# A change to a kernel

A Trainium2 kernel in raw Bass. Each change is traced through the code before it is run; then its result is given, and at the end why.

## The inputs

The reference program's inputs, by name, type and shape:

~~~text
x: float32 [4096, 256]
adj: float32 [4096, 4096]
L0_gnn_W: float32 [256, 256]
L0_gnn_b: float32 [256]
L1_gnn_W: float32 [256, 256]
~~~

## The kernel

This version passes the check below.

~~~python
from contextlib import ExitStack
import concourse.bass as bass
from concourse import mybir
P = 128
N = 4096
F = 256
T = N // P
PAIRS = T // 2
GT = 8
GROUPS = T // GT
SLOTS = GT // 2
KS = 8
CS = 4
KT = F // P
HALF = N // 2
BITS = 32
G = F + 2
F32 = mybir.dt.float32
F32R = mybir.dt.float32r
BF16 = mybir.dt.bfloat16
I32 = mybir.dt.int32
U8 = mybir.dt.uint8
U16 = mybir.dt.uint16
U32 = mybir.dt.uint32
ALU = mybir.AluOpType
ACT = mybir.ActivationFunctionType
LN_EPS = 1e-5
EPS = 1e-10
ATANH_MAX = 0.99999988079071044921875
SERIES_BELOW = 0.25
SERIES = [1.0 / (2 * n + 1) for n in range(9)]
def adj_resnorm(nc, x, adj, w0, bias, w1, out):
    x_rows = x.rearrange("(k w c) f -> w k (c f)", k=KS, c=CS)
    out_rows = out.rearrange("(k w c) f -> k w (c f)", k=KS, c=CS)
    adj_rows = adj.rearrange("(k w c) j -> k c w j", k=KS, c=CS)
    with ExitStack() as ctx:
        def sb(name, shape, dt):
            return ctx.enter_context(nc.sbuf_tensor(name, shape, dt))
        def psum(name, shape, dt):
            return ctx.enter_context(nc.psum_tensor(name, shape, dt))
        def sem(name):
            return ctx.enter_context(nc.semaphore(name))
        feats = sb("feats", [P, T, 2, G], F32R)
        bits = sb("bits", [P, 2, N], U16)
        nodes = sb("nodes", [P, T, F], F32)
        wide = sb("wide", [P, T * G], F32)
        planes = sb("planes", [P, BITS, 2 * P], U16)
        pass0 = sb("pass0", [P, BITS * 2 * P], U16)
        ones_zeros = sb("ones_zeros", [P, 2, BITS, P], F32R)
        w0_sb = sb("w0_sb", [P, KT, F], F32)
        w1_sb = sb("w1_sb", [P, KT, F], F32)
        bias_sb = sb("bias_sb", [P, F], F32)
        ident = sb("ident", [P, P], F32)
        ones_bf = sb("ones_bf", [P, 1], BF16)
        junk = sb("junk", [P, F], F32)
        junk2 = sb("junk2", [P, F], F32)
        stats = sb("stats", [P, GT, 6], F32)
        moments = sb("moments", [P, GT, 2], F32)
        rows_of = {n: sb(n, [P, T], F32) for n in (
            "inv_deg", "mean", "var", "rstd0", "ratio", "mx_ss", "nom_ss", "u_ss")}
        small = {n: sb(n, [P, T], F32) for n in (
            "half", "neg_half", "rstd", "x_norm", "v0", "v1", "v2", "v3", "arg", "fun", "atanh", "gamma1", "scale",
            "ss", "den", "alpha", "mx_norm", "inv_den", "coef", "length", "warm")}
        below = sb("below", [P, T], U32)
        mask = pass0[:, 0:N].bitcast(U8).rearrange("p (b j) -> p b j", b=2)
        mask_words = pass0[:, 0:N].bitcast(I32).rearrange("p (b j) -> p b j", b=2)
        colsum = pass0[:, N:N + N // 2].bitcast(I32)
        colsum_bytes = pass0[:, N:N + N // 2].bitcast(U8)
        fold4 = pass0[:, 6144:7168].bitcast(I32)
        fold2 = pass0[:, 7168:7680].bitcast(I32)
        packed = pass0[:, 7680:8192].bitcast(I32).rearrange("p (b j) -> p b j", b=2)
        packed_f32 = pass0[:, 7680:8192].bitcast(F32).rearrange("p (b j) -> p b j", b=2)
        planes_of = [planes[:, :, :], pass0[:, :].rearrange("p (s i) -> p s i", s=BITS)]
        scratch = planes[:, :, :].rearrange("p b i -> p (b i)")
        xT = scratch[:, 0:2 * 2 * F].bitcast(F32).rearrange("p (b f) -> p b f", b=2)
        hid = scratch[:, 4 * F:8 * F].bitcast(F32).rearrange("p (b f) -> p b f", b=2)
        x_ring = nodes[:, 0:2 * CS, :]
        counts = pass0[:, 0:N].bitcast(BF16)
        x1_ring = pass0[:, 0:N].bitcast(F32).rearrange("p (b f) -> p b f", b=GT)
        x1T = pass0[:, 6144:7168].bitcast(F32).rearrange("p (b f) -> p b f", b=2)
        chunks = wide[:, 0:4 * HALF].rearrange("p (q j) -> p q j", q=4)
        x_again = wide[:, 0:T * F].rearrange("p (t f) -> p t f", t=T)
        mx = x_again
        sums = wide[:, :].rearrange("p (t g) -> p t g", t=T)
        p_rows = psum("p_rows", [P, 2, 512], F32)
        p_dense = psum("p_dense", [P, 2, 512], F32)
        p_bits = psum("p_bits", [P, 512], F32)
        p_sums = psum("p_sums", [P, 2, 512], F32)
        p_deg = psum("p_deg", [P, 512], F32)
        w_landed = sem("w_landed")
        x_landed = [sem(f"x_landed{i}") for i in range(2)]
        xa_landed = sem("xa_landed")
        adj_landed = [sem(f"adj_landed{i}") for i in range(4)]
        const_ready = sem("const_ready")
        x_transposed = sem("x_transposed")
        xT_stored = sem("xT_stored")
        dense_done = sem("dense_done")
        split_step = sem("split_step")
        chunk_masked = sem("chunk_masked")
        fold_step = sem("fold_step")
        packed_ready = sem("packed_ready")
        bytes_counted = sem("bytes_counted")
        bits_transposed = sem("bits_transposed")
        bits_stored = sem("bits_stored")
        unpacked = sem("unpacked")
        converted = sem("converted")
        product_done = sem("product_done")
        sums_stored = sem("sums_stored")
        counts_ready = sem("counts_ready")
        deg_done = sem("deg_done")
        wait_passed = sem("wait_passed")
        x1_ready = sem("x1_ready")
        mx_stored = sem("mx_stored")
        feats_ready = sem("feats_ready")
        nom_ss_done = sem("nom_ss_done")
        hid_ready = sem("hid_ready")
        hi_done = sem("hi_done")
        step = sem("step")
        square_arg = sem("square_arg")
        pow_arg = sem("pow_arg")
        pow_done = sem("pow_done")
        act_arg = sem("act_arg")
        act_done = sem("act_done")
        warmed = sem("warmed")
        u_ss_done = sem("u_ss_done")
        rows_out = sem("rows_out")
        out_stored = sem("out_stored")
        block = ctx.enter_context(nc.Block())
        @block.sync
        def _(sp):
            sp.dma_start(w0_sb[:, :, :], w0.rearrange("(k p) n -> p k n", p=P)).then_inc(w_landed, 16)
            sp.dma_start(bias_sb[:, :], bias.rearrange("(a n) -> a n", a=1).broadcast_to((P, F))).then_inc(w_landed, 16)
            sp.dma_start(w1_sb[:, :, :], w1.rearrange("(k p) n -> p k n", p=P)).then_inc(w_landed, 16)
            with sp.Fori(0, KS) as k:
                for c in range(CS):
                    for h in range(2):
                        q = 2 * (c % 2) + h
                        sp.wait_ge(chunk_masked, 2 * CS * k + 2 * c + h + 1)
                        sp.dma_start(chunks[:, q, :], adj_rows[bass.ds(k, 1), c, :, h * HALF:(h + 1) * HALF])\
                            .then_inc(adj_landed[q], 16)
            sp.wait_ge(chunk_masked, 4 + 2 * T)
            sp.dma_start(x_again.rearrange("p (k c) f -> p k (c f)", c=CS), x_rows).then_inc(xa_landed, 16)
            with sp.Fori(0, GROUPS) as g:
                for h in range(2):
                    k = 2 * g + h
                    sp.wait_ge(rows_out, k + 1)
                    sp.dma_start(out_rows[bass.ds(k, 1), :, :],
                                 nodes[:, bass.ds(CS * k, CS), :].rearrange("p c f -> p (c f)"))\
                        .then_inc(out_stored, 16)
            sp.wait_ge(out_stored, 16 * KS)
        @block.gpsimd
        def _(pool):
            pool.memset(ident[:, :], 0.0).then_inc(const_ready, 1)
            pool.wait_ge(const_ready, 1)
            pool.affine_select(out=ident[:, :], in_=ident[:, :], compare_op=ALU.not_equal, fill=1.0, base=0,
                               pattern=[[-1, P]], channel_multiplier=1).then_inc(const_ready, 1)
            pool.memset(ones_bf[:, :], 1.0).then_inc(const_ready, 1)
            pool.memset(small["half"][:, :], 0.5)
            pool.memset(small["neg_half"][:, :], -0.5)
            pool.memset(colsum, 0)
            pool.memset(feats[:, :, 0, F + 1:G].bitcast(F32), 1.0)
            pool.memset(feats[:, :, 1, F + 1:G].bitcast(F32), 0.0).then_inc(const_ready, 1)
            pool.wait_ge(const_ready, 4)
            pool.sem_inc(bytes_counted, 2)
            with pool.Fori(0, PAIRS) as v:
                for b in range(2):
                    pool.wait_ge(chunk_masked, 4 + 4 * v + 2 * b + 2)
                    pool.wait_ge(bytes_counted, 2 + 2 * v + b)
                    pool.tensor_tensor(colsum, colsum, mask_words[:, b, :], ALU.add)\
                        .then_inc(bytes_counted, 1)
            def power(n, exponent, width):
                pool.wait_ge(pow_arg, n + 1)
                pool.tensor_tensor(small["v1"][:, 0:width], small["v0"][:, 0:width], exponent[:, 0:width], ALU.pow)\
                    .then_inc(pow_done, 1)
            with pool.Fori(0, GROUPS) as q:
                power(q, small["neg_half"], GT)
            power(GROUPS, small["half"], T)
            with pool.Fori(0, GROUPS) as q:
                power(GROUPS + 1 + q, small["half"], GT)
            with pool.Fori(0, GROUPS) as g:
                power(2 * GROUPS + 1 + 3 * g, small["half"], 2 * GT)
                power(2 * GROUPS + 1 + 3 * g + 1, small["half"], GT)
                power(2 * GROUPS + 1 + 3 * g + 2, small["neg_half"], GT)
        @block.scalar
        def _(act):
            def load_x(k, par):
                act.dma_start(x_ring[:, par * CS:(par + 1) * CS, :].rearrange("p c f -> p (c f)"),
                              x_rows[:, bass.ds(k, 1), :]).then_inc(x_landed[par], 16)
            act.sem_inc(nom_ss_done, 1)
            act.sem_inc(u_ss_done, 1)
            act.sem_inc(warmed, 1)
            act.sem_inc(mx_stored, 4)
            load_x(0, 0)
            load_x(1, 1)
            def store_xT(n, b, dst=xT):
                act.wait_ge(x_transposed, n + 1)
                act.wait_ge(dense_done, n + 1)
                act.activation(dst[:, b, :], p_rows[:, b, 0:F], ACT.Copy).then_inc(xT_stored, 1)
            def high_part(n, b):
                act.wait_ge(hid_ready, 2 + n + 1)
                act.activation(feats[:, bass.ds(n, 1), 0, 0:F], hid[:, b, :], ACT.Copy).then_inc(hi_done, 1)
            def chunk(kk, last):
                for par in range(2):
                    for c in range(CS):
                        n = 8 * kk + 4 * par + c
                        if not (last and par == 1 and c == CS - 1):
                            store_xT(n + 1, (c + 1) % 2)
                        high_part(n, c % 2)
                        if c == CS - 2 and not last:
                            act.wait_ge(x_landed[par], 16 * (kk + 1))
                            load_x(2 * kk + 2 + par, par)
            def store_bits(v):
                act.wait_ge(bits_transposed, 2 + 2 * v + 2)
                act.activation(bits[:, :, bass.ds(2 * P * v, 2 * P)],
                               p_bits[:, 0:2 * P].bitcast(U16).rearrange("p (i h) -> p h i", h=2),
                               ACT.Copy).then_inc(bits_stored, 1)
            store_xT(0, 0)
            with act.Fori(0, KS // 4) as kk:
                chunk(kk, False)
            store_bits(0)
            for kk in range(KS // 4, KS // 2):
                chunk(kk, kk == KS // 2 - 1)
            def convert(v, b, buf=0):
                act.wait_ge(unpacked, v + 1)
                act.wait_ge(product_done, 2 * v + b + 1)
                act.activation(ones_zeros[:, b, :, :], planes_of[buf][:, :, b * P:(b + 1) * P], ACT.Copy)\
                    .then_inc(converted, 1)
            def store_sums(n, dst, src):
                act.wait_ge(product_done, 2 + n + 1)
                act.activation(dst, src, ACT.Copy).then_inc(sums_stored, 1)
            def store0(s, b):
                store_sums(2 * s + b, nodes[:, bass.ds(2 * s + b, 1), :], p_sums[:, b, 0:F])
            def store1(s, b):
                act.wait_ge(product_done, 2 + T + 2 * s + b + 1)
                act.wait_ge(nom_ss_done, 2 * s + b + 1)
                act.activation(junk[:, :], p_sums[:, b, 0:F], ACT.Square,
                               accum_out=rows_of["nom_ss"][:, bass.ds(2 * s + b, 1)]).then_inc(nom_ss_done, 1)
                act.wait_ge(nom_ss_done, 2 * s + b + 2)
                store_sums(T + 2 * s + b, sums[:, bass.ds(2 * s + b, 1), :], p_sums[:, b, 0:G])
            convert(0, 0)
            with act.Fori(0, PAIRS - 1) as s:
                convert(s, 1)
                store_bits(s + 1)
                convert(s + 1, 0)
                store0(s, 0)
                store0(s, 1)
            convert(PAIRS - 1, 1)
            store0(PAIRS - 1, 0)
            store0(PAIRS - 1, 1)
            def function(n, which, following, width=GT):
                act.wait_ge(act_arg, n + 1)
                act.activation(small["fun"][:, 0:width], small["arg"][:, 0:width], which).then_inc(act_done, 1)
                act.wait_ge(warmed, n + 1)
                act.activation(small["warm"][:, 0:1], small["half"][:, 0:1], following).then_inc(warmed, 1)
            def rows_of_group(q, n, which, after, last=False):
                for i in range(GT):
                    t = GT * q + i
                    b = i % 2
                    if not (last and i == GT - 1):
                        store_xT(T + t + 1, (b + 1) % 2, x1T)
                    act.wait_ge(dense_done, 2 + T + t + 1)
                    act.activation(mx[:, bass.ds(t, 1), :], p_dense[:, b, 0:F], ACT.Copy).then_inc(mx_stored, 1)
                    act.wait_ge(mx_stored, 4 + 2 * t)
                    act.activation(junk[:, :], p_dense[:, b, 0:F], ACT.Square,
                                   accum_out=rows_of["mx_ss"][:, bass.ds(t, 1)]).then_inc(mx_stored, 1)
                    if i == after:
                        function(n, which, ACT.Tanh, T if which == ACT.Ln else GT)
            store_xT(T, 0, x1T)
            rows_of_group(0, 0, ACT.Ln, 5)
            with act.Fori(1, GROUPS - 1) as q:
                rows_of_group(q, q, ACT.Tanh, 3)
            rows_of_group(GROUPS - 1, GROUPS - 1, ACT.Tanh, 3, last=True)
            convert(PAIRS, 0)
            function(GROUPS, ACT.Tanh, ACT.Ln)
            convert(PAIRS, 1)
            def functions(g, piece):
                base = 1 + GROUPS + 4 * g
                if piece == 0:
                    function(base, ACT.Ln, ACT.Tanh)
                    function(base + 1, ACT.Tanh, ACT.Ln)
                if piece == 1:
                    function(base + 2, ACT.Ln, ACT.Tanh)
                if piece == 2:
                    act.wait_ge(square_arg, g + 1)
                    for i in range(GT):
                        t = GT * g + i
                        act.wait_ge(u_ss_done, t + 1)
                        act.activation(junk2[:, :], sums[:, bass.ds(t, 1), 0:F], ACT.Square,
                                       accum_out=rows_of["u_ss"][:, bass.ds(t, 1)]).then_inc(u_ss_done, 1)
                    function(base + 3, ACT.Tanh, ACT.Ln)
            def products(g, with_functions=True, first=False, last=False):
                for slot in range(SLOTS):
                    s = SLOTS * g + slot
                    if not (first and slot == 0):
                        convert(PAIRS + s, 1, slot % 2)
                    if with_functions and slot > 0:
                        functions(g - 1, slot - 1)
                    if not (last and slot == SLOTS - 1):
                        convert(PAIRS + s + 1, 0, (slot + 1) % 2)
                    store1(s, 0)
                    store1(s, 1)
            products(0, False, first=True)
            with act.Fori(1, GROUPS - 1) as g:
                products(g)
            products(GROUPS - 1, last=True)
            for piece in range(SLOTS - 1):
                functions(GROUPS - 1, piece)
        @block.tensor
        def _(pe):
            pe.sem_inc(dense_done, 2)
            pe.sem_inc(bits_transposed, 2)
            pe.sem_inc(product_done, 2)
            pe.wait_ge(const_ready, 4)
            pe.wait_ge(w_landed, 48)
            def transpose_rows(rows, b):
                for k in range(KT):
                    last = pe.transpose(p_rows[:, b, k * P:(k + 1) * P], rows[:, k * P:(k + 1) * P], ident[:, :])
                last.then_inc(x_transposed, 1)
            def dense(n, b, rows_T, w):
                pe.wait_ge(xT_stored, n + 1)
                for k in range(KT):
                    last = pe.matmul(p_dense[:, b, 0:F], rows_T[:, b, k * P:(k + 1) * P], w[:, k, :],
                                     start=(k == 0), stop=(k == KT - 1))
                last.then_inc(dense_done, 1)
            def features(kk, last=False):
                for c in range(2 * CS):
                    if c % CS == CS - 1 and not (last and c > CS):
                        nxt = (c + 1) // CS % 2
                        pe.wait_ge(x_landed[nxt], 16 * (kk + (2 if nxt == 0 else 1)))
                    if not (last and c == 2 * CS - 1):
                        transpose_rows(x_ring[:, (c + 1) % (2 * CS), :], (c + 1) % 2)
                    pe.wait_ge(hid_ready, 2 * CS * kk + c + 1)
                    dense(2 * CS * kk + c, c % 2, xT, w0_sb)
            def transpose_bits(v):
                pe.wait_ge(packed_ready, 2 * v + 2)
                pe.wait_ge(bits_stored, v + 1)
                for b in range(2):
                    pe.transpose(p_bits[:, b * P:(b + 1) * P], packed_f32[:, b, :], ident[:, :])\
                        .then_inc(bits_transposed, 1)
            pe.wait_ge(x_landed[0], 16)
            transpose_rows(x_ring[:, 0, :], 0)
            with pe.Fori(0, KS // 4) as kk:
                features(kk)
            transpose_bits(0)
            for kk in range(KS // 4, KS // 2):
                features(kk, last=kk == KS // 2 - 1)
            def product_part(b, width, tiles):
                for t in tiles:
                    plane = 8 * (t % CS) + t // CS
                    for part in range(2):
                        last = pe.matmul(p_sums[:, b, 0:width], ones_zeros[:, b, plane, :],
                                         feats[:, t, part, 0:width],
                                         start=(t == 0 and part == 0),
                                         stop=(t == T - 1 and part == 1))
                return last
            def product(n, b, width):
                pe.wait_ge(converted, n + 1)
                pe.wait_ge(sums_stored, n + 1)
                product_part(b, width, range(T)).then_inc(product_done, 1)
            pe.wait_ge(split_step, 2 + T)
            with pe.Fori(0, PAIRS - 2) as s:
                transpose_bits(s + 1)
                for b in range(2):
                    product(2 * s + b, b, F)
            transpose_bits(PAIRS - 1)
            product(T - 4, 0, F)
            pe.wait_ge(counts_ready, 1)
            by_tile = counts.rearrange("p (k w c) -> p k w c", k=KS, c=CS)
            for k in range(KS):
                for c in range(CS):
                    last = pe.matmul(p_deg[:, CS * k + c:CS * k + c + 1], by_tile[:, k, :, c], ones_bf[:, :],
                                     start=True, stop=True)
            last.then_inc(deg_done, 1)
            product(T - 3, 1, F)
            product(T - 2, 0, F)
            product(T - 1, 1, F)
            def x1_dense(q, last=False):
                for i in range(GT):
                    t = GT * q + i
                    if not (last and i == GT - 1):
                        pe.wait_ge(x1_ready, t + 2)
                        transpose_rows(x1_ring[:, (i + 1) % GT, :], (i + 1) % 2)
                    pe.wait_ge(mx_stored, 2 * t + 2)
                    dense(T + t, i % 2, x1T, w1_sb)
            pe.wait_ge(x1_ready, 1)
            transpose_rows(x1_ring[:, 0, :], 0)
            with pe.Fori(0, GROUPS - 1) as q:
                x1_dense(q)
            x1_dense(GROUPS - 1, last=True)
            for b in range(2):
                pe.wait_ge(converted, T + b + 1)
                pe.wait_ge(sums_stored, T + b + 1)
                pe.wait_ge(feats_ready, T - GT)
                product_part(b, G, range(0, T - GT))
            pe.wait_ge(feats_ready, T)
            for b in range(2):
                product_part(b, G, range(T - GT, T)).then_inc(product_done, 1)
            with pe.Fori(1, PAIRS) as s:
                for b in range(2):
                    product(T + 2 * s + b, b, G)
        @block.vector
        def _(dve):
            dve.sem_inc(chunk_masked, 4)
            dve.sem_inc(hid_ready, 2)
            dve.sem_inc(split_step, 2)
            dve.sem_inc(bits_stored, 1)
            dve.sem_inc(sums_stored, 2)
            dve.wait_ge(w_landed, 48)
            def split(n, b):
                lo = feats[:, bass.ds(n, 1), 1, 0:F]
                hi = feats[:, bass.ds(n, 1), 0, 0:F]
                dve.wait_ge(hi_done, n + 1)
                dve.tensor_tensor(lo, hid[:, b, :], hi.bitcast(F32), ALU.subtract).then_inc(split_step, 1)
            def hidden(n, b):
                dve.wait_ge(dense_done, 2 + n + 1)
                dve.wait_ge(split_step, n + 1)
                dve.tensor_tensor(hid[:, b, :], p_dense[:, b, 0:F], bias_sb[:, :], ALU.add).then_inc(hid_ready, 1)
            def mask_half(v, b, h):
                if h == 0:
                    dve.wait_ge(bytes_counted, 2 * v + b + 1)
                dve.wait_ge(adj_landed[2 * b + h], 16 * (v + 1))
                dve.tensor_scalar(mask[:, b, h * HALF:(h + 1) * HALF], chunks[:, 2 * b + h, :], 0.0, None,
                                  ALU.not_equal).then_inc(chunk_masked, 1)
            def fold(v, b):
                n = 2 * v + b
                words = mask_words[:, b, :]
                dve.wait_ge(chunk_masked, 4 + 2 * n + 2)
                dve.scalar_tensor_tensor(out=fold4, in0=words[:, 512:1024], scalar=4, in1=words[:, 0:512],
                                         op0=ALU.logical_shift_left, op1=ALU.bitwise_or).then_inc(fold_step, 1)
                dve.wait_ge(fold_step, 2 * n + 1)
                dve.scalar_tensor_tensor(out=fold2, in0=fold4[:, 256:512], scalar=2, in1=fold4[:, 0:256],
                                         op0=ALU.logical_shift_left, op1=ALU.bitwise_or).then_inc(fold_step, 1)
                dve.wait_ge(fold_step, 2 * n + 2)
                dve.wait_ge(bits_transposed, n + 1)
                dve.scalar_tensor_tensor(out=packed[:, b, :], in0=fold2[:, 128:256], scalar=1, in1=fold2[:, 0:128],
                                         op0=ALU.logical_shift_left, op1=ALU.bitwise_or).then_inc(packed_ready, 1)
            def pack(v, b):
                mask_half(v, b, 0)
                mask_half(v, b, 1)
                fold(v, b)
            def unpack(v, rows):
                dve.wait_ge(bits_stored, 1 + v + 1)
                unpack_rows(v, rows)
            def unpack_rows(v, rows, buf=0, ahead=1):
                if not isinstance(v, int) or v > 0:
                    dve.wait_ge(converted, 2 * (v - ahead + 1))
                for h in range(2):
                    for s in range(16):
                        last = dve.tensor_scalar(planes_of[buf][:, 16 * h + s, :], bits[:, h, rows], s, 1,
                                                 ALU.logical_shift_right, ALU.bitwise_and)
                last.then_inc(unpacked, 1)
            with dve.Fori(0, 2) as v:
                hidden(T // 2 * v, 0)
                for i in range(T // 2):
                    n = T // 2 * v + i
                    if i < T // 2 - 1:
                        hidden(n + 1, (i + 1) % 2)
                    split(n, i % 2)
                    if i % 8 == 1:
                        mask_half(v, i // 8, 0)
                    if i % 8 == 4:
                        mask_half(v, i // 8, 1)
                    if i % 8 == 6:
                        fold(v, i // 8)
            dve.wait_ge(split_step, 2 + T)
            unpack(0, bass.ds(0, 2 * P))
            with dve.Fori(0, PAIRS - 2) as s:
                pack(s + 2, 0)
                unpack(s + 1, bass.ds(2 * P * (s + 1), 2 * P))
                pack(s + 2, 1)
            dve.wait_ge(bytes_counted, 2 + T)
            dve.tensor_copy(counts, colsum_bytes).then_inc(counts_ready, 1)
            unpack(PAIRS - 1, bass.ds(2 * P * (PAIRS - 1), 2 * P))
            class Steps:
                base, made = 0, 0
            def link(ins):
                Steps.made += 1
                ins.then_inc(step, 1)
                dve.wait_ge(step, Steps.base + Steps.made)
            def settle():
                dve.sem_inc(wait_passed, 1)
            class Asked:
                pow, act = 0, 0
            class Rows:
                width = T
            def sm(n):
                return small[n][:, 0:Rows.width]
            def ts(dst, a, s1, s2, op0, op1=None):
                if op1 is None:
                    link(dve.tensor_scalar(sm(dst), sm(a), s1, None, op0))
                else:
                    link(dve.tensor_scalar(sm(dst), sm(a), s1, s2, op0, op1))
            def tt(dst, a, b, op=ALU.mult):
                link(dve.tensor_tensor(sm(dst), sm(a), sm(b), op))
            def recip(dst, a):
                link(dve.reciprocal(sm(dst), sm(a)))
            def power():
                dve.sem_inc(pow_arg, 1)
                Asked.pow += 1
                dve.wait_ge(pow_done, Asked.pow)
                settle()
            def ask_function():
                dve.sem_inc(act_arg, 1)
                Asked.act += 1
            def await_function():
                dve.wait_ge(act_done, Asked.act)
                settle()
            def norm_of(dst, sum_of_squares):
                ts("v0", sum_of_squares, EPS * EPS, None, ALU.max)
                power()
                link(dve.tensor_copy(sm(dst), sm("v1")))
            def norm_from(dst, factor, length):
                tt("v2", factor, length)
                link(dve.scalar_tensor_tensor(out=sm("v2"), in0=sm("v2"), scalar=-1.0, in1=sm("v2"), op0=ALU.mult,
                                              op1=ALU.max))
                ts(dst, "v2", EPS, None, ALU.max)
            def atanh_of(a):
                ts("v1", a, ATANH_MAX, None, ALU.min)
                ts("v2", "v1", -1.0, 1.0, ALU.mult, ALU.add)
                ts("v3", "v1", 1.0, None, ALU.add)
                recip("v2", "v2")
                tt("arg", "v3", "v2")
                ask_function()
                tt("v2", "v1", "v1")
                ts("v3", "v2", SERIES[-1], None, ALU.mult)
                for c in SERIES[-2:0:-1]:
                    link(dve.scalar_tensor_tensor(out=sm("v3"), in0=sm("v3"), scalar=c, in1=sm("v2"), op0=ALU.add,
                                                  op1=ALU.mult))
                link(dve.scalar_tensor_tensor(out=sm("v3"), in0=sm("v3"), scalar=SERIES[0], in1=sm("v1"), op0=ALU.add,
                                              op1=ALU.mult))
                link(dve.tensor_scalar(below[:, 0:Rows.width], sm("v1"), SERIES_BELOW, None, ALU.is_lt))
                await_function()
                ts("atanh", "fun", 0.5, None, ALU.mult)
                settle()
                link(dve.copy_predicated(sm("atanh"), below[:, 0:Rows.width], sm("v3")))
            def row(t):
                return nodes[:, bass.ds(t, 1), :].rearrange("p a f -> p (a f)")
            def stats_of(q, residual):
                for i in range(GT):
                    last = residual(GT * q + i)
                link(last)
                settle()
                for i in range(GT):
                    last = dve.bn_stats(stats[:, i, :], row(GT * q + i))
                link(last)
                settle()
                for i in range(GT):
                    last = dve.bn_aggr(moments[:, i, :], stats[:, i, :])
                link(last)
            dve.wait_ge(deg_done, 1)
            link(dve.reciprocal(rows_of["inv_deg"][:, :], p_deg[:, 0:T]))
            dve.wait_ge(xa_landed, 16)
            def residual0(g):
                dve.wait_ge(sums_stored, 2 + GT * (g + 1))
                stats_of(g, lambda t: dve.scalar_tensor_tensor(
                    out=row(t), in0=row(t), scalar=rows_of["inv_deg"][:, bass.ds(t, 1)],
                    in1=x_again[:, bass.ds(t, 1), :].rearrange("p a f -> p (a f)"), op0=ALU.mult, op1=ALU.add))
                link(dve.tensor_scalar(sm("v0"), moments[:, :, 1], LN_EPS, None, ALU.add))
                dve.sem_inc(pow_arg, 1)
                Asked.pow += 1
                group = bass.ds(GT * g, GT)
                dve.tensor_copy(rows_of["mean"][:, group], moments[:, :, 0])
                link(dve.tensor_copy(rows_of["var"][:, group], moments[:, :, 1]))
            def deviations(g):
                dve.wait_ge(pow_done, Asked.pow)
                settle()
                link(dve.tensor_copy(rows_of["rstd0"][:, bass.ds(GT * g, GT)], sm("v1")))
            def x1_row(t, dst):
                return dve.tensor_scalar(dst, row(t), rows_of["mean"][:, bass.ds(t, 1)],
                                         rows_of["rstd0"][:, bass.ds(t, 1)], ALU.subtract, ALU.mult)
            def x1_rows(q, half):
                if not (isinstance(q, int) and q == 0):
                    dve.wait_ge(x_transposed, T + GT * (q - 1) + (half + 1) * GT // 2)
                    settle()
                for i in range(half * GT // 2, (half + 1) * GT // 2):
                    x1_row(GT * q + i, x1_ring[:, i, :]).then_inc(x1_ready, 1)
            def x1_lengths():
                link(dve.tensor_tensor(sm("v2"), rows_of["var"][:, :], rows_of["rstd0"][:, :], ALU.mult))
                link(dve.scalar_tensor_tensor(out=sm("v2"), in0=sm("v2"), scalar=float(F), in1=rows_of["rstd0"][:, :],
                                              op0=ALU.mult, op1=ALU.mult))
                norm_of("x_norm", "v2")
                atanh_of("x_norm")
                recip("v1", "x_norm")
                link(dve.tensor_tensor(rows_of["ratio"][:, :], sm("v1"), sm("atanh"), ALU.mult))
            def weigh(q, between=lambda: None):
                group = bass.ds(GT * q, GT)
                dve.wait_ge(mx_stored, 4 + 2 * GT * (q + 1))
                settle()
                link(dve.tensor_copy(sm("ss"), rows_of["mx_ss"][:, group]))
                norm_of("mx_norm", "ss")
                link(dve.tensor_tensor(sm("arg"), sm("mx_norm"), rows_of["ratio"][:, group], ALU.mult))
                ask_function()
                ts("v2", "mx_norm", EPS, None, ALU.is_gt)
                recip("v1", "mx_norm")
                tt("v2", "v1", "v2")
                await_function()
                tt("v1", "fun", "v2")
                tt("v2", "v1", "v1")
                tt("v2", "v2", "ss")
                ts("v2", "v2", -1.0, 1.0, ALU.mult, ALU.add)
                recip("v2", "v2")
                ts("v2", "v2", 2.0, 1e-15, ALU.mult, ALU.max)
                tt("scale", "v1", "v2")
                between()
                for i in range(GT):
                    last = dve.tensor_scalar(feats[:, bass.ds(GT * q + i, 1), 0, 0:F], mx[:, bass.ds(GT * q + i, 1), :],
                                             small["scale"][:, i:i + 1], None, ALU.mult)
                link(last)
                ts("gamma1", "v2", 1.0, None, ALU.subtract)
                link(dve.tensor_scalar(feats[:, group, 0, F], sm("gamma1"), 1.0, None, ALU.mult))
                link(dve.tensor_tensor(feats[:, group, 1, F], sm("gamma1"), feats[:, group, 0, F].bitcast(F32),
                                       ALU.subtract))
                for i in range(GT):
                    t = GT * q + i
                    dve.scalar_tensor_tensor(
                        out=feats[:, bass.ds(t, 1), 1, 0:F], in0=mx[:, bass.ds(t, 1), :],
                        scalar=small["scale"][:, i:i + 1], in1=feats[:, bass.ds(t, 1), 0, 0:F].bitcast(F32),
                        op0=ALU.mult, op1=ALU.subtract).then_inc(feats_ready, 1)
            def in_loop(body, first, end, steps, powers, functions):
                base, pows, acts = Steps.base + Steps.made, Asked.pow, Asked.act
                with dve.Fori(first, end) as q:
                    Steps.base, Steps.made = base + steps * (q - first), 0
                    Asked.pow, Asked.act = pows + powers * (q - first), acts + functions * (q - first)
                    body(q)
                    assert Steps.made <= steps, Steps.made
                    if Steps.made < steps:
                        dve.sem_inc(step, steps - Steps.made)
                turns = end - first
                Steps.base, Steps.made = base + steps * turns, 0
                Asked.pow, Asked.act = pows + powers * turns, acts + functions * turns
            Rows.width = GT
            residual0(0)
            deviations(0)
            x1_rows(0, 0)
            x1_rows(0, 1)
            for g in range(1, GROUPS):
                residual0(g)
                deviations(g)
            x1_rows(1, 0)
            Rows.width = T
            x1_lengths()
            Rows.width = GT
            x1_rows(1, 1)
            unpack_rows(PAIRS, bass.ds(0, 2 * P))
            def turn(q):
                weigh(q, lambda: x1_rows(q + 2, 0))
                x1_rows(q + 2, 1)
            in_loop(turn, 0, GROUPS - 2, 24, 1, 1)
            weigh(GROUPS - 2)
            weigh(GROUPS - 1)
            def midpoint(g):
                dve.wait_ge(sums_stored, 2 + T + GT * (g + 1))
                dve.wait_ge(nom_ss_done, 1 + GT * (g + 1))
                settle()
                group = bass.ds(GT * g, GT)
                dve.tensor_copy(sm("ss"), rows_of["nom_ss"][:, group])
                dve.tensor_copy(sm("alpha"), sums[:, group, F + 1])
                link(dve.tensor_copy(sm("den"), sums[:, group, F]))
                ts("v0", "den", 0.0, None, ALU.is_ge)
                ts("v0", "v0", 2.0, -1.0, ALU.mult, ALU.add)
                link(dve.scalar_tensor_tensor(out=sm("v1"), in0=sm("den"), scalar=-1.0, in1=sm("den"), op0=ALU.mult,
                                              op1=ALU.max))
                ts("v1", "v1", EPS, None, ALU.max)
                tt("v1", "v1", "v0")
                recip("inv_den", "v1")
                tt("v2", "inv_den", "inv_den")
                tt("v2", "v2", "ss")
                ts("v2", "v2", -1.0, 1.0, ALU.mult, ALU.add)
                ts("v0", "v2", EPS, None, ALU.max)
                link(dve.tensor_scalar(small["v0"][:, GT:2 * GT], sm("ss"), 1e-38, None, ALU.max))
                power()
                link(dve.tensor_copy(sm("length"), small["v1"][:, GT:2 * GT]))
                ts("v1", "v1", 1.0, None, ALU.add)
                recip("v1", "v1")
                tt("coef", "inv_den", "v1")
                norm_from("x_norm", "coef", "length")
                atanh_of("x_norm")
                tt("arg", "atanh", "alpha")
                ask_function()
                recip("v1", "x_norm")
                tt("coef", "coef", "v1")
                await_function()
                tt("coef", "coef", "fun")
            def rectified(g):
                norm_from("x_norm", "coef", "length")
                atanh_of("x_norm")
                recip("v1", "x_norm")
                tt("v1", "v1", "atanh")
                tt("coef", "coef", "v1")
                for i in range(GT):
                    nom = sums[:, bass.ds(GT * g + i, 1), 0:F]
                    last = dve.tensor_scalar(nom, nom, small["coef"][:, i:i + 1], 0.0, ALU.mult, ALU.max)
                last.then_inc(square_arg, 1)
            def mapped(g):
                dve.wait_ge(u_ss_done, 1 + GT * (g + 1))
                settle()
                link(dve.tensor_copy(sm("v2"), rows_of["u_ss"][:, bass.ds(GT * g, GT)]))
                norm_of("arg", "v2")
                ask_function()
                recip("v2", "arg")
                await_function()
                tt("coef", "fun", "v2")
                stats_of(g, residual_of(g))
                link(dve.tensor_scalar(sm("v0"), moments[:, :, 1], LN_EPS, None, ALU.add))
                power()
                link(dve.tensor_copy(sm("rstd"), sm("v1")))
            def residual_of(g):
                turns = iter(range(GT))
                return lambda t: dve.scalar_tensor_tensor(
                    out=row(t), in0=sums[:, bass.ds(t, 1), 0:F].rearrange("p a f -> p (a f)"),
                    scalar=small["coef"][:, (i := next(turns)):i + 1], in1=row(t), op0=ALU.mult, op1=ALU.add)
            def last_norm(g):
                for i in range(GT):
                    last = dve.tensor_scalar(row(GT * g + i), row(GT * g + i), moments[:, i, 0:1],
                                             small["rstd"][:, i:i + 1], ALU.subtract, ALU.mult)
                    if i % CS == CS - 1:
                        last.then_inc(rows_out, 1)
            pieces = [midpoint, rectified, mapped, last_norm]
            def unpack_for(g, slot):
                s = SLOTS * g + slot + 2
                unpack_rows(PAIRS + s, bass.ds(2 * P * s, 2 * P), slot % 2, 2)
            def group_turn(g, last=False):
                for slot in range(SLOTS):
                    if not (last and slot >= SLOTS - 2):
                        unpack_for(g, slot)
                    pieces[slot](g - 1)
            unpack_rows(PAIRS + 1, bass.ds(2 * P, 2 * P), 1, 2)
            for slot in range(SLOTS):
                unpack_for(0, slot)
                for i in range(GT):
                    last = x1_row(GT * slot + i, row(GT * slot + i))
            link(last)
            in_loop(group_turn, 1, GROUPS - 1, 96, 3, 4)
            group_turn(GROUPS - 1, last=True)
            for piece in pieces:
                piece(GROUPS - 1)
_INS = ["x", "adj", "L0_gnn_W", "L0_gnn_b", "L1_gnn_W"]
def kernel(**inputs):
    import numpy as _np
    import concourse.bacc as _bacc
    from concourse import mybir as _mybir
    from concourse.bass_utils import run_bass_kernel_spmd as _run
    nc = _bacc.Bacc("TRN2", target_bir_lowering=False, num_devices=1, dynamic_dma_scratch_size=512)
    arrays, args = {}, []
    for name in _INS:
        a = _np.ascontiguousarray(inputs[name])
        arrays[f"in_{name}_dram"] = a
        args.append(nc.dram_tensor(f"in_{name}_dram", a.shape, _mybir.dt.from_np(a.dtype), kind="ExternalInput").ap())
    args.append(nc.dram_tensor("out_0_dram", (N, F), F32, kind="ExternalOutput").ap())
    adj_resnorm(nc, *args)
    r = _run(nc, [arrays], core_ids=[0])
    return r.results[0]["out_0_dram"]
~~~

## The check

Each version is built for the chip and then run in the instruction-level simulator with its race detector on. The run must end, and the outputs must be finite and agree with the reference within bounds. A version can fail by a data race, a semaphore race, a deadlock, NaN or inf, wrong values, a read of memory that it has not written, or a refusal by the build. The simulator fills memory that was never written with NaN and refuses most reads of bytes that still belong to an earlier tile.

## Change 1, to the kernel above

~~~diff
--- before.py
+++ after.py
@@ -57,10 +57,10 @@
         stats = sb("stats", [P, GT, 6], F32)
         moments = sb("moments", [P, GT, 2], F32)
         rows_of = {n: sb(n, [P, T], F32) for n in (
-            "inv_deg", "mean", "var", "rstd0", "ratio", "mx_ss", "nom_ss", "u_ss")}
+            "inv_deg", "mean", "rstd0", "length0", "ratio", "mx_ss", "nom_ss", "u_ss")}
         small = {n: sb(n, [P, T], F32) for n in (
             "half", "neg_half", "rstd", "x_norm", "v0", "v1", "v2", "v3", "arg", "fun", "atanh", "gamma1", "scale",
-            "ss", "den", "alpha", "mx_norm", "inv_den", "coef", "length", "warm")}
+            "ss", "den", "alpha", "mx_norm", "inv_den", "coef", "length", "warm", "exponents")}
         below = sb("below", [P, T], U32)
         mask = pass0[:, 0:N].bitcast(U8).rearrange("p (b j) -> p b j", b=2)
         mask_words = pass0[:, 0:N].bitcast(I32).rearrange("p (b j) -> p b j", b=2)
@@ -157,6 +157,8 @@
             pool.memset(ones_bf[:, :], 1.0).then_inc(const_ready, 1)
             pool.memset(small["half"][:, :], 0.5)
             pool.memset(small["neg_half"][:, :], -0.5)
+            pool.memset(small["exponents"][:, 0:GT], -0.5)
+            pool.memset(small["exponents"][:, GT:2 * GT], 0.5)
             pool.memset(colsum, 0)
             pool.memset(feats[:, :, 0, F + 1:G].bitcast(F32), 1.0)
             pool.memset(feats[:, :, 1, F + 1:G].bitcast(F32), 0.0).then_inc(const_ready, 1)
@@ -172,15 +174,17 @@
                 pool.wait_ge(pow_arg, n + 1)
                 pool.tensor_tensor(small["v1"][:, 0:width], small["v0"][:, 0:width], exponent[:, 0:width], ALU.pow)\
                     .then_inc(pow_done, 1)
+            for q in range(GROUPS):
+                at = 2 * GT * (q % 2)
+                pool.wait_ge(pow_arg, q + 1)
+                pool.tensor_tensor(small["v1"][:, at:at + 2 * GT], small["v0"][:, at:at + 2 * GT],
+                                   small["exponents"][:, 0:2 * GT], ALU.pow).then_inc(pow_done, 1)
             with pool.Fori(0, GROUPS) as q:
-                power(q, small["neg_half"], GT)
-            power(GROUPS, small["half"], T)
-            with pool.Fori(0, GROUPS) as q:
-                power(GROUPS + 1 + q, small["half"], GT)
+                power(GROUPS + q, small["half"], GT)
             with pool.Fori(0, GROUPS) as g:
-                power(2 * GROUPS + 1 + 3 * g, small["half"], 2 * GT)
-                power(2 * GROUPS + 1 + 3 * g + 1, small["half"], GT)
-                power(2 * GROUPS + 1 + 3 * g + 2, small["neg_half"], GT)
+                power(2 * GROUPS + 3 * g, small["half"], 2 * GT)
+                power(2 * GROUPS + 3 * g + 1, small["half"], GT)
+                power(2 * GROUPS + 3 * g + 2, small["neg_half"], GT)
         @block.scalar
         def _(act):
             def load_x(k, par):
@@ -252,7 +256,7 @@
                 act.activation(small["fun"][:, 0:width], small["arg"][:, 0:width], which).then_inc(act_done, 1)
                 act.wait_ge(warmed, n + 1)
                 act.activation(small["warm"][:, 0:1], small["half"][:, 0:1], following).then_inc(warmed, 1)
-            def rows_of_group(q, n, which, after, last=False):
+            def rows_of_group(q, served, last=False):
                 for i in range(GT):
                     t = GT * q + i
                     b = i % 2
@@ -263,13 +267,13 @@
                     act.wait_ge(mx_stored, 4 + 2 * t)
                     act.activation(junk[:, :], p_dense[:, b, 0:F], ACT.Square,
                                    accum_out=rows_of["mx_ss"][:, bass.ds(t, 1)]).then_inc(mx_stored, 1)
-                    if i == after:
-                        function(n, which, ACT.Tanh, T if which == ACT.Ln else GT)
+                    if i in served:
+                        function(*served[i])
             store_xT(T, 0, x1T)
-            rows_of_group(0, 0, ACT.Ln, 5)
-            with act.Fori(1, GROUPS - 1) as q:
-                rows_of_group(q, q, ACT.Tanh, 3)
-            rows_of_group(GROUPS - 1, GROUPS - 1, ACT.Tanh, 3, last=True)
+            rows_of_group(0, {})
+            rows_of_group(1, {6: (0, ACT.Ln, ACT.Tanh, T)})
+            rows_of_group(2, {4: (1, ACT.Tanh, ACT.Tanh)})
+            rows_of_group(3, {3: (2, ACT.Tanh, ACT.Tanh), 7: (3, ACT.Tanh, ACT.Tanh)}, last=True)
             convert(PAIRS, 0)
             function(GROUPS, ACT.Tanh, ACT.Ln)
             convert(PAIRS, 1)
@@ -555,16 +559,21 @@
                 stats_of(g, lambda t: dve.scalar_tensor_tensor(
                     out=row(t), in0=row(t), scalar=rows_of["inv_deg"][:, bass.ds(t, 1)],
                     in1=x_again[:, bass.ds(t, 1), :].rearrange("p a f -> p (a f)"), op0=ALU.mult, op1=ALU.add))
-                link(dve.tensor_scalar(sm("v0"), moments[:, :, 1], LN_EPS, None, ALU.add))
+                at = 2 * GT * (g % 2)
+                dve.tensor_scalar(small["v0"][:, at + GT:at + 2 * GT], moments[:, :, 1], float(F), 1e-38, ALU.mult,
+                                  ALU.max)
+                link(dve.tensor_scalar(small["v0"][:, at:at + GT], moments[:, :, 1], LN_EPS, None, ALU.add))
                 dve.sem_inc(pow_arg, 1)
-                Asked.pow += 1
                 group = bass.ds(GT * g, GT)
-                dve.tensor_copy(rows_of["mean"][:, group], moments[:, :, 0])
-                link(dve.tensor_copy(rows_of["var"][:, group], moments[:, :, 1]))
+                link(dve.tensor_copy(rows_of["mean"][:, group], moments[:, :, 0]))
             def deviations(g):
-                dve.wait_ge(pow_done, Asked.pow)
-                settle()
-                link(dve.tensor_copy(rows_of["rstd0"][:, bass.ds(GT * g, GT)], sm("v1")))
+                at = 2 * GT * (g % 2)
+                group = bass.ds(GT * g, GT)
+                dve.wait_ge(pow_done, g + 1)
+                settle()
+                dve.tensor_copy(rows_of["rstd0"][:, group], small["v1"][:, at:at + GT])
+                link(dve.tensor_tensor(rows_of["length0"][:, group], small["v1"][:, at + GT:at + 2 * GT],
+                                       small["v1"][:, at:at + GT], ALU.mult))
             def x1_row(t, dst):
                 return dve.tensor_scalar(dst, row(t), rows_of["mean"][:, bass.ds(t, 1)],
                                          rows_of["rstd0"][:, bass.ds(t, 1)], ALU.subtract, ALU.mult)
@@ -575,10 +584,7 @@
                 for i in range(half * GT // 2, (half + 1) * GT // 2):
                     x1_row(GT * q + i, x1_ring[:, i, :]).then_inc(x1_ready, 1)
             def x1_lengths():
-                link(dve.tensor_tensor(sm("v2"), rows_of["var"][:, :], rows_of["rstd0"][:, :], ALU.mult))
-                link(dve.scalar_tensor_tensor(out=sm("v2"), in0=sm("v2"), scalar=float(F), in1=rows_of["rstd0"][:, :],
-                                              op0=ALU.mult, op1=ALU.mult))
-                norm_of("x_norm", "v2")
+                link(dve.tensor_scalar(sm("x_norm"), rows_of["length0"][:, :], EPS, None, ALU.max))
                 atanh_of("x_norm")
                 recip("v1", "x_norm")
                 link(dve.tensor_tensor(rows_of["ratio"][:, :], sm("v1"), sm("atanh"), ALU.mult))
@@ -593,6 +599,7 @@
                 ts("v2", "mx_norm", EPS, None, ALU.is_gt)
                 recip("v1", "mx_norm")
                 tt("v2", "v1", "v2")
+                between()
                 await_function()
                 tt("v1", "fun", "v2")
                 tt("v2", "v1", "v1")
@@ -601,7 +608,6 @@
                 recip("v2", "v2")
                 ts("v2", "v2", 2.0, 1e-15, ALU.mult, ALU.max)
                 tt("scale", "v1", "v2")
-                between()
                 for i in range(GT):
                     last = dve.tensor_scalar(feats[:, bass.ds(GT * q + i, 1), 0, 0:F], mx[:, bass.ds(GT * q + i, 1), :],
                                              small["scale"][:, i:i + 1], None, ALU.mult)
@@ -630,24 +636,28 @@
                 Asked.pow, Asked.act = pows + powers * turns, acts + functions * turns
             Rows.width = GT
             residual0(0)
+            residual0(1)
             deviations(0)
             x1_rows(0, 0)
             x1_rows(0, 1)
-            for g in range(1, GROUPS):
-                residual0(g)
-                deviations(g)
+            residual0(2)
+            deviations(1)
+            residual0(3)
             x1_rows(1, 0)
+            deviations(2)
+            x1_rows(1, 1)
+            deviations(3)
+            Asked.pow = GROUPS
             Rows.width = T
             x1_lengths()
             Rows.width = GT
-            x1_rows(1, 1)
             unpack_rows(PAIRS, bass.ds(0, 2 * P))
-            def turn(q):
-                weigh(q, lambda: x1_rows(q + 2, 0))
-                x1_rows(q + 2, 1)
-            in_loop(turn, 0, GROUPS - 2, 24, 1, 1)
-            weigh(GROUPS - 2)
-            weigh(GROUPS - 1)
+            x1_rows(2, 0)
+            weigh(0, lambda: x1_rows(2, 1))
+            x1_rows(3, 0)
+            weigh(1, lambda: x1_rows(3, 1))
+            weigh(2)
+            weigh(3)
             def midpoint(g):
                 dve.wait_ge(sums_stored, 2 + T + GT * (g + 1))
                 dve.wait_ge(nom_ss_done, 1 + GT * (g + 1))
~~~

### Trace

1. The diff by hunk:
 - `rows_of` drops `var` and gains `length0`; `small` gains `exponents`.
 - Pool: two memsets fill `exponents[0:8]` and `[8:16]`.
 - Pool: four unrolled pows of 16 columns at `at = 0,16,0,16`, no width-T pow, and later pows renumbered from 9+ to 8+.
 - ACT: `rows_of_group` takes a `served` dict; function 0 moves to group 1 tile 6, function 1 to group 2 tile 4, functions 2 and 3 to group 3 tiles 3 and 7.
 - DVE: `residual0`, `deviations` and `x1_lengths` are rewritten; `between()` moves before `await_function()`; the driver is reordered and `in_loop(turn…)` is unrolled.

2. Space per partition. feats 66048, bits 16384, nodes 32768, wide 33024, planes 16384, pass0 16384 and ones_zeros 32768 give 213760. Weights, bias and ident add 5632 (219392). ones_bf (say 32), two junks, stats and moments give 221728. `rows_of` 1024, `small` 22×128 = 2816 and `below` 128 give 225696. With 512 of DMA scratch this is 226208, against 224 KiB = 229376. Growth is 128 bytes and about 3 KiB remains.

3. Does anything still name `var`? Its uses were in `residual0` and `x1_lengths`, both replaced. `length0` is written by `deviations(0..3)`, 8 columns each, so all 32 exist before `rows_of["length0"][:, :]` is read. `exponents[:, 0:2 * GT]` is exactly what the memsets cover. They precede the fourth `const_ready` increment on Pool, and `pool.wait_ge(const_ready, 4)` stands before any pow. Each Q7 core also reads only partitions it wrote itself.

4. Are the operands legal? Pool pow takes fp32 SBUF operands, [128,16] on all three. The DVE mult/max `tensor_scalar` reads `moments[:, :, 1]`, shape [128,8], and writes 8 columns. `float(F)` and `1e-38` are immediates. No PSUM reaches Pool.

5. Double buffering of `v0`/`v1`. DVE order is residual0(0), residual0(1), deviations(0), x1_rows(0,·), residual0(2), deviations(1), residual0(3), x1_rows(1,0), deviations(2), x1_rows(1,1), deviations(3).
 - residual0(0) writes v0[8:16], then v0[0:8] with `link`, then pow_arg=1. residual0(1) writes v0[16:32] and pow_arg=2, disjoint from what pow 0 reads.
 - deviations(0) waits `pow_done >= 1`, then reads v1[0:16].
 - residual0(2) writes v0[0:16]. Could pow 0 still be reading it? The `pow_done, g + 1` wait of deviations(0) rules that out. pow 2 writes v1[0:16] only after pow_arg ≥ 3, which follows the linked read in deviations(0).
 - residual0(3) reuses v0[16:32] after deviations(1) waited for 2; pow 3 needs pow_arg ≥ 4, after deviations(1)'s linked read of v1[16:32].
 Both halves are ordered in both directions.

6. Unlinked instructions. The first `tensor_scalar` into v0[at+GT:] carries no increment, and the next DVE instruction does. The Trainium skill's PSUM page gives the VectorE queue as strict FIFO, and the kernel's `last.then_inc(unpacked, 1)` hands 32 writes to ACT on that basis. The `rstd0` copy has the same linked follower before x1 rows read it. The read of `moments` for v0 precedes a linked instruction, so the next group's `bn_aggr` is behind it.

7. Values. v1 holds (var+eps)^-0.5 and sqrt(max(256·var, 1e-38)). Their product is sqrt(256·var)·rstd, the root of the old `v2`. The clamp `max(…, EPS)` equals the old sqrt(max(v2, EPS²)). The result in `x_norm` is unchanged apart from rounding.

8. pow counters. residual0 raises pow_arg to 4, `Asked.pow = GROUPS` gives 4, and `x1_lengths` asks none. weigh(0) raises pow_arg to 5 and waits pow_done 5; Pool's `power(GROUPS + 0)` waits pow_arg ≥ 5. weigh(3) reaches 8. midpoint(0) raises 9; Pool `power(8, half, 16)` waits for 9. `in_loop(group_turn, …, 3, 4)` takes its base from 8, matching `2 * GROUPS + 3 * g`.

9. Function counters. x1_lengths asks 1; weigh(0..3) ask 2..5. ACT serves 0..3 inside the groups and `function(GROUPS, …)` as the fifth; then `base = 1 + GROUPS + 4 * g` = 5. Function 0 carries width T, Ln; the others default to GT, Tanh. `warmed` starts at 1 and grows once per function, so its waits for 1..5 are met.

10. Can function 0 deadlock? ACT at group 1, i=6 (t=14) first runs `store_xT(T+15)`, needing tile 15 transposed, hence x1_ready ≥ 16. x1_rows(1,1) made 16 before `x1_lengths`. That call waits x_transposed T+8: tiles 0..7 need only the eight rows of x1_rows(0,·), and `rows_of_group(0, {})` needs no function. x1_lengths then raises act_arg to 1, and ACT answers.

11. Function 1 at t=20: `store_xT(T+21)` needs x1_ready ≥ 22. x1_rows(2,0) gives 20, and weigh(0) now runs x1_rows(2,1), reaching 24, before `await_function()`. Would that half block? It waits x_transposed T+16; PE transposes tile 15 while at t=14, requiring only x1_ready 16. weigh(0)'s own `mx_stored` wait is 4+16 = 20, group 0's total. It holds.

12. Function 2 at t=27: tile 28 needs x1_ready ≥ 29. x1_rows(3,0) waits T+20, already possible with 24 rows ready, and gives 28. weigh(1) waits mx_stored 36 (group 1), asks, then runs x1_rows(3,1) after T+24; tile 23 needs x1_ready 24. That gives 32 before awaiting. ACT had function 1's argument, so it passes t=20 and reaches t=27.

13. Function 3 is asked by weigh(2), after mx_stored ≥ 52 (groups 0..2). ACT serves it at t=31 with nothing left to transpose. weigh(3) waits 68 = 4+64; the t=31 square precedes function 3, so this is reachable. Function 4 follows `convert(PAIRS, 0)`, which needs unpacked 17 and product_done 33; unpack_rows(PAIRS) is issued before weigh(0), and pass 0 ends at 34.

14. Moved buffers. `mx` aliases `x_again`: tile t is overwritten only after x1 row t, which follows residual0 of that group. Group 3's residual precedes x1_rows(3,·). x1_ring slots are overwritten only after the matching x_transposed wait inside `x1_rows`. `fun` is rewritten only after the prior weigh's linked read, and `arg` only after its `await_function()`. `v2` in weigh is untouched by `between()`, which makes no `link`, so step numbers stay consecutive.

15. Weighing: no fault emerged. The riskiest accesses are pow 2's write of v1[0:16], closed by `pool.wait_ge(pow_arg, q + 1)` behind deviations(0)'s linked read, and the function 1 wait, closed by `between()` ahead of `await_function()`. The forecast is a pass, with small residual doubt over space and the detector.

Verdict before the run: it passes the check (chance of passing: 92 in 100).

### Result

The version passed the check.

## Why change 1 passed

A near version deadlocked:

~~~text
DeadlockException: Deadlock detected!
simulate(): machine quiescent with 10 timeline(s) still parked — deadlock:
  Core 0: DVE waits for ACT, ACT waits for PE, PE waits for DVE.
  The program has branches, so an instruction said to be still to come may never run.
  Core 0: DVE is stuck at I-3302 (EventSemaphore, just before kernel.py:494): act_done (Sem137) is 0 and must be >= 1. ACT I-670 (Activation, kernel.py:256) would add 1, but comes 5 instructions after I-663, where ACT is stuck; 16 more instructions would add to it.
[cut]
~~~

From that version to this one:

~~~diff
--- before.py
+++ after.py
@@ -272,6 +272,6 @@
             store_xT(T, 0, x1T)
             rows_of_group(0, {})
-            rows_of_group(1, {7: (0, ACT.Ln, ACT.Tanh, T)})
-            rows_of_group(2, {5: (1, ACT.Tanh, ACT.Tanh)})
+            rows_of_group(1, {6: (0, ACT.Ln, ACT.Tanh, T)})
+            rows_of_group(2, {4: (1, ACT.Tanh, ACT.Tanh)})
             rows_of_group(3, {3: (2, ACT.Tanh, ACT.Tanh), 7: (3, ACT.Tanh, ACT.Tanh)}, last=True)
             convert(PAIRS, 0)
@@ -600,4 +600,5 @@
                 recip("v1", "mx_norm")
                 tt("v2", "v1", "v2")
+                between()
                 await_function()
                 tt("v1", "fun", "v2")
@@ -608,5 +609,4 @@
                 ts("v2", "v2", 2.0, 1e-15, ALU.mult, ALU.max)
                 tt("scale", "v1", "v2")
-                between()
                 for i in range(GT):
                     last = dve.tensor_scalar(feats[:, bass.ds(GT * q + i, 1), 0, 0:F], mx[:, bass.ds(GT * q + i, 1), :],
@@ -653,10 +653,10 @@
             Rows.width = GT
             unpack_rows(PAIRS, bass.ds(0, 2 * P))
-            def turn(q):
-                weigh(q, lambda: x1_rows(q + 2, 0))
-                x1_rows(q + 2, 1)
-            in_loop(turn, 0, GROUPS - 2, 24, 1, 1)
-            weigh(GROUPS - 2)
-            weigh(GROUPS - 1)
+            x1_rows(2, 0)
+            weigh(0, lambda: x1_rows(2, 1))
+            x1_rows(3, 0)
+            weigh(1, lambda: x1_rows(3, 1))
+            weigh(2)
+            weigh(3)
             def midpoint(g):
                 dve.wait_ge(sums_stored, 2 + T + GT * (g + 1))
~~~

The easiest place to break is ACT's order in `rows_of_group`: `store_xT(T + t + 1, ...)` runs before the `function` served at tile t, for every tile but the last. ACT can therefore answer only if DVE has already produced row t+1 (`x1_ready` at least t+2) without needing that answer. This rule comes from the code.

In the near version function 0 sat at `7`, tile 15, so ACT first needed tile 16 transposed and PE needed `x1_ready` 17. DVE had made 16 rows and stood in `x1_lengths`, awaiting `act_done` 1, with `x1_rows(2, 0)` still ahead. That is the printed ring DVE, ACT, PE. ACT's stuck I-663 is likely the `x_transposed` wait, since the message does not name it.

Index `6` closes it: at tile 14 ACT first needs tile 15 transposed, which takes 16 rows, and `x1_rows(1, 1)` precedes `x1_lengths`.

Function 1 had the same shape, though no run reached it. At `5`, tile 21, it needed 23 rows, while `weigh(0)` awaited its answer before `between()`, with 16 made. Now `x1_rows(2, 0)` precedes `weigh(0)` and `between()` precedes `await_function()`. That makes 24 rows, and tile 20 needs 22.

The kernel before the change served the first function at tile 5, needing 7 rows with 12 made.

On a chip. No chip run of this version is shown, and a pass in the simulator leaves that open.

The trace in hindsight. The forecast was right. Step 10 decided it: tile 14 needs `x1_ready` 16, exactly what `x1_rows(1, 1)` leaves; steps 11 to 13 do the same for functions 1 to 3. The near run confirms that one tile later hangs. Step 15 ranks function 1 as the risky wait, while the near run stopped at function 0, already closed in step 10.

Step 1 is false in "later pows renumbered from 9+ to 8+": that holds only for the last loop. The `weigh` pows went from 5..8 to 4..7, as step 8 correctly uses.

The pass settles the doubts over space (226208 of 229376 bytes recounts) and over the detector.

To carry over. When a served request is moved along an engine's unrolled loop, count what that engine must consume before reaching it, and check that the requester produced that much before it starts to await the answer.
